# A change to a kernel

A Trainium2 kernel in Tile for eight cores. Each change is traced through the code before it is run; then its result is given, and at the end why.

## The inputs

From the reference program:

~~~python
kernel_name = 'mk_seq_postln_d1_jaxref_r8_7a7bdb'
~~~

The reference program's inputs, by name, type and shape, before any split over the cores:

~~~text
L0_attn_x: bfloat16 [4, 1024, 128]
L0_attn_time_decay: bfloat16 [128]
L0_attn_time_first: bfloat16 [128]
L0_attn_time_mix_k: bfloat16 [1, 1, 128]
L0_attn_time_mix_v: bfloat16 [1, 1, 128]
L0_attn_time_mix_r: bfloat16 [1, 1, 128]
L0_attn_W_key: bfloat16 [128, 128]
L0_attn_W_value: bfloat16 [128, 128]
L0_attn_W_receptance: bfloat16 [128, 128]
L0_attn_W_output: bfloat16 [128, 128]
L0_ffn_centroids: bfloat16 [8, 128]
L0_ffn_routing_bias: bfloat16 [8]
L0_ffn_Wfc_r: bfloat16 [8, 512, 128]
L0_ffn_Wproj_r: bfloat16 [8, 128, 512]
L0_ffn_Wfc_sh: bfloat16 [2, 512, 128]
L0_ffn_Wproj_sh: bfloat16 [2, 128, 512]
~~~

## The kernel

This version passes the check below.

~~~python
import concourse.bass as bass
import concourse.tile as tile
from concourse import mybir
BF = mybir.dt.bfloat16
F32 = mybir.dt.float32
I32 = mybir.dt.int32
ALU = mybir.AluOpType
ACT = mybir.ActivationFunctionType
ENG = mybir.EngineType
ALL8 = ("core_a", "core_b", "hbm")
GROUPS = [list(range(8))]
T = 512
NG = 4
C = 128
NC = T // C
RCLAMP = 40.0
def input_shard_spec():
    return {
        "L0_attn_x": (("core_a", "core_b"), None, None),
        "L0_ffn_Wfc_r": (ALL8, None, None),
        "L0_ffn_Wproj_r": (ALL8, None, None),
        "L0_ffn_Wfc_sh": (None, ALL8, None),
        "L0_ffn_Wproj_sh": (None, None, ALL8),
    }
def kernel(tc, ins, outs):
    nc = tc.nc
    V, S, P_, G = nc.vector, nc.scalar, nc.tensor, nc.gpsimd
    out = outs[0]
    x = ins["L0_attn_x"]
    def vec(n):
        t = ins["L0_attn_" + n]
        v = t[0, 0, :] if len(t.shape) == 3 else t[:]
        return v.rearrange("(p o) -> p o", o=1)
    with (
        tc.sbuf_pool(name="const", bufs=1) as cp,
        tc.sbuf_pool(name="work", bufs=1) as wp,
        tc.sbuf_pool(name="hbuf", bufs=4) as hb_pool,
        tc.sbuf_pool(name="small", bufs=2) as sp,
        tc.psum_pool(name="pup", bufs=3) as pu,
        tc.psum_pool(name="pone", bufs=5) as po,
        tc.manual_schedule(engines={ENG.PE, ENG.DVE, ENG.Activation, ENG.Pool, ENG.SP}),
    ):
        def const(shape, dt, name):
            return cp.tile(shape, dt, name=name)
        def one(shape, dt, name):
            return po.tile(shape, dt, name=name, tag="one")
        def upt(shape, dt, name):
            return pu.tile(shape, dt, name=name, tag="up")
        x0 = const([128, NG, 128], BF, "x0")
        x1h = const([128, NG, 128], BF, "x1h")
        wraw = const([128, 4, 128], BF, "wraw")
        vecs = {n: const([128, 1], BF, n) for n in ("time_decay", "time_first", "time_mix_k", "time_mix_v", "time_mix_r")}
        pidt = const([128, 1], I32, "pidt")
        fraw = const([128, 5, 128], BF, "fraw")
        praw = const([128, 5, 128], BF, "praw")
        craw = const([8, 128], BF, "craw")
        biasb = const([128, 8], BF, "biasb")
        ident = const([128, 128], BF, "ident")
        identf = const([128, 128], F32, "identf")
        ramp = const([128, T], F32, "ramp")
        epsb = const([128, 1], F32, "epsb")
        mhalf = const([128, 1], F32, "mhalf")
        S.dma_start(out=x0[:], in_=x[0, 0:T, :].rearrange("(p g) c -> p g c", g=NG))
        nc.sync.dma_start(out=wraw[:, 0, :], in_=ins["L0_attn_W_key"][:, :])
        nc.sync.dma_start(out=vecs["time_decay"][:], in_=vec("time_decay"))
        nc.sync.dma_start(out=vecs["time_mix_k"][:], in_=vec("time_mix_k"))
        S.dma_start(out=x1h[:], in_=x[0, T : 2 * T, :].rearrange("(p g) c -> p g c", g=NG))
        S.preload_act_table_set("natural_log_exp_and_others")
        G.memset(ident[:], 0.0)
        G.affine_select(
            out=ident[:], in_=ident[:], compare_op=ALU.not_equal, fill=1.0, base=0,
            pattern=[[-1, 128]], channel_multiplier=1,
        )
        G.dma_start(out=pidt[:], in_=nc.partition_id_tensor[:, :].partition_broadcast(128))
        G.iota(ramp[:], [[-1, T]], base=T - 1, channel_multiplier=0, allow_small_or_imprecise_dtypes=True)
        G.dma_start(out=fraw[:, 0:4, :], in_=ins["L0_ffn_Wfc_r"][0].rearrange("(k p) d -> p k d", p=128))
        G.dma_start(out=fraw[:, 4, :], in_=ins["L0_ffn_Wfc_sh"][:, :, :].rearrange("n f d -> (n f) d"))
        G.dma_start(
            out=praw[:, 4, :].rearrange("d (n f) -> d n f", n=2),
            in_=ins["L0_ffn_Wproj_sh"][:, :, :].rearrange("n d f -> d n f"),
        )
        nc.sync.dma_start(out=wraw[:, 1, :], in_=ins["L0_attn_W_value"][:, :])
        nc.sync.dma_start(out=vecs["time_mix_v"][:], in_=vec("time_mix_v"))
        nc.sync.dma_start(out=vecs["time_first"][:], in_=vec("time_first"))
        nc.sync.dma_start(out=praw[:, 0:4, :], in_=ins["L0_ffn_Wproj_r"][0].rearrange("d (k f) -> d k f", k=4))
        nc.sync.dma_start(out=wraw[:, 2, :], in_=ins["L0_attn_W_receptance"][:, :])
        nc.sync.dma_start(out=vecs["time_mix_r"][:], in_=vec("time_mix_r"))
        nc.sync.dma_start(out=wraw[:, 3, :], in_=ins["L0_attn_W_output"][:, :])
        G.dma_start(out=craw[:], in_=ins["L0_ffn_centroids"][:, :])
        G.dma_start(
            out=biasb[:], in_=ins["L0_ffn_routing_bias"][:].rearrange("(o e) -> o e", o=1).partition_broadcast(128)
        )
        xpT = const([128, T + 1], BF, "xpT")
        xoT = const([128, T + 1], BF, "xoT")
        dz = const([128, T], BF, "dz")
        V.memset(dz[:], 0.0)
        V.memset(xpT[:, 0:1], 0.0)
        V.memset(epsb[:], 1e-5)
        V.memset(mhalf[:], -0.5)
        spin = upt([128, T], F32, "spin")
        def warm(n):
            for _ in range(n):
                P_.matmul(spin[:], dz[:, 0:128], dz[:], start=True, stop=True)
        G.memset(identf[:], 0.0)
        G.affine_select(
            out=identf[:], in_=identf[:], compare_op=ALU.not_equal, fill=1.0, base=0,
            pattern=[[-1, 128]], channel_multiplier=1,
        )
        mixf = {n: const([128, 2], F32, "mixf" + n) for n in "kvr"}
        def mix(n, eng):
            eng.tensor_copy(mixf[n][:, 0:1], vecs["time_mix_" + n][:])
            eng.tensor_scalar(mixf[n][:, 1:2], vecs["time_mix_" + n][:], -1.0, 1.0, op0=ALU.mult, op1=ALU.add)
        w1 = {n: const([128, 128], BF, "w1" + n) for n in "kvr"}
        w2 = {n: const([128, 128], BF, "w2" + n) for n in "kvr"}
        wo = const([128, 128], BF, "wo")
        def wtrans(i, name):
            tp = one([128, 128], BF, "tpw" + name)
            P_.transpose(tp[:], wraw[:, i, :], ident[:])
            return tp
        def wscale(n, tp, eng):
            for w, i in ((w1, 0), (w2, 1)):
                if eng is V:
                    V.tensor_scalar(w[n][:], tp[:], mixf[n][:, i : i + 1], None, op0=ALU.mult)
                else:
                    S.activation(w[n][:], tp[:], ACT.Copy, scale=mixf[n][:, i : i + 1])
        def proj(n, src, name):
            ps = one([128, T], F32, name)
            P_.matmul(ps[:], w1[n][:], src[:, 1 : T + 1], start=True, stop=False)
            P_.matmul(ps[:], w2[n][:], src[:, 0:T], start=False, stop=True)
            return ps
        def untok(dst, tp):
            S.copy(dst[:, 1:].rearrange("c (p g) -> c p g", g=NG), tp[:].rearrange("c (g p) -> c p g", g=NG))
        f = const([128, 1], F32, "f")
        nf = const([128, 1], F32, "nf")
        ob = const([128, 1], F32, "ob")
        fi = const([128, 1], I32, "fi")
        i0 = const([128, 128], BF, "i0")
        i1 = const([128, 128], BF, "i1")
        wcol = const([128, 1], F32, "wcol")
        rampw = const([128, T], F32, "rampw")
        warm(6)
        tpx = upt([128, T], BF, "tpx")
        for g in range(NG):
            P_.transpose(tpx[:, g * 128 : (g + 1) * 128], x0[:, g, :], ident[:])
        tpk = wtrans(0, "k")
        S.activation(wcol[:], vecs["time_decay"][:], ACT.Exp)
        untok(xpT, tpx)
        V.tensor_scalar(fi[:], pidt[:], 1, None, op0=ALU.bitwise_and)
        V.tensor_copy(f[:], fi[:])
        V.tensor_scalar(wcol[:], wcol[:], -1.0, None, op0=ALU.mult)
        V.tensor_scalar(i1[:], ident[:], f[:], None, op0=ALU.mult)
        V.tensor_tensor(i0[:], ident[:], i1[:], op=ALU.subtract)
        mix("k", V)
        wscale("k", tpk, V)
        V.tensor_scalar(nf[:], f[:], -1.0, None, op0=ALU.mult)
        V.tensor_scalar(ob[:], f[:], -1.0, 1e38, op0=ALU.add, op1=ALU.mult)
        V.tensor_scalar(xoT[:, 0:1], xpT[:, T : T + 1], f[:], None, op0=ALU.mult)
        S.activation(rampw[:], ramp[:], ACT.Identity, scale=wcol[:])
        txo = upt([128, T], F32, "txo")
        for g in range(NG):
            P_.matmul(txo[:, g * 128 : (g + 1) * 128], x0[:, g, :], i0[:], start=True, stop=False)
            P_.matmul(txo[:, g * 128 : (g + 1) * 128], x1h[:, g, :], i1[:], start=False, stop=True)
        untok(xoT, txo)
        kp = proj("k", xpT, "kp")
        tpv = wtrans(1, "v")
        tpr = wtrans(2, "r")
        mix("v", G)
        wscale("v", tpv, V)
        zn = wp.tile([128, T], F32, name="zn")
        noend = const([128, 1], F32, "noend")
        O = wp.tile([128, T + 1], F32, name="O")
        V.tensor_tensor_reduce(
            out=zn[:], in0=kp[:], in1=rampw[:], scale=-1.0, scalar=3e38, op0=ALU.add, op1=ALU.min, accum_out=noend[:]
        )
        V.tensor_scalar(O[:, 0:1], noend[:], nf[:], ob[:], op0=ALU.mult, op1=ALU.add)
        ez = wp.tile([128, T], F32, name="ez")
        qe = const([128, 1], F32, "qe")
        pe = const([128, 1], F32, "pe")
        S.activation(ez[:], zn[:], ACT.Exp, scale=-1.0, bias=noend[:], accum_out=qe[:])
        k = proj("k", xoT, "k")
        mix("r", G)
        wscale("r", tpr, S)
        wmine = const([128, 10, 128], BF, "wmine")
        wsh = const([128, 8, 2, 128], BF, "wsh")
        wrf = const([128, 8, 4, 128], BF, "wrf")
        wrp = const([128, 8, 4, 128], BF, "wrp")
        tpf = upt([128, 5, 128], BF, "tpf")
        for i in range(5):
            P_.transpose(tpf[:, i, :], fraw[:, (i + 4) % 5, :], ident[:])
        tpq = upt([128, 5, 128], BF, "tpq")
        for i in range(5):
            P_.transpose(tpq[:, i, :], praw[:, (i + 4) % 5, :], ident[:])
        vp = proj("v", xpT, "vp")
        v = proj("v", xoT, "v")
        r = proj("r", xoT, "r")
        S.copy(wmine[:, 0, :], tpf[:, 0, :])
        S.copy(wmine[:, 1, :], tpq[:, 0, :])
        S.copy(wmine[:, 2:6, :], tpf[:, 1:5, :])
        S.activation(wmine[:, 6:10, :], tpq[:, 1:5, :], ACT.Copy, scale=0.5)
        with tc.collective(replica_groups=GROUPS, shared_outs=[wsh[:], wrf[:], wrp[:]], sems=3) as cc:
            incs = []
            for s_, (dst, lo, hi) in zip(cc.sems, ((wsh, 0, 2), (wrf, 2, 6), (wrp, 6, 10))):
                incs.append(cc.remote_dma_broadcast_einops(
                    dst[:].rearrange("p r k f -> p r (k f)"),
                    wmine[:, lo:hi, :].rearrange("p k f -> p (k f)"),
                    remote_sem=s_, repeat="R p f -> S p R f",
                ))
            for s_, inc, dst in zip(cc.sems, incs, (wsh, wrf, wrp)):
                cc.wait_inc(s_, inc, acquire=[dst[:]])
        uw = const([128, 1], F32, "uw")
        rlim = const([128, 1], F32, "rlim")
        d = wp.tile([128, T], F32, name="d")
        dpos = wp.tile([128, T], F32, name="dpos")
        dneg = wp.tile([128, T], F32, name="dneg")
        dlim = wp.tile([128, T], F32, name="dlim")
        A2 = wp.tile([128, T], F32, name="A2")
        B2 = wp.tile([128, T], BF, name="B2")
        R = wp.tile([128, T], BF, name="R")
        Q = wp.tile([128, T + 1], F32, name="Q")
        P = wp.tile([128, T + 1], F32, name="P")
        vs = wp.tile([128, T], BF, name="vs")
        er = wp.tile([128, T], F32, name="er")
        Bv = wp.tile([128, T], BF, name="Bv")
        num = wp.tile([128, T], F32, name="num")
        den = wp.tile([128, T], F32, name="den")
        lnd = wp.tile([128, T], F32, name="lnd")
        rec = wp.tile([128, T], F32, name="rec")
        rw = wp.tile([128, T], BF, name="rw")
        V.tensor_add(uw[:], vecs["time_first"][:], wcol[:])
        V.tensor_scalar(rlim[:], uw[:], -1.0, RCLAMP, op0=ALU.mult, op1=ALU.add)
        def stab(lo, hi):
            stab1(lo, hi)
            stab2(lo, hi)
        def stab1(lo, hi):
            s, s1 = slice(lo, hi), slice(lo + 1, hi + 1)
            V.tensor_tensor_scan(
                O[:, s1], wcol[:].to_broadcast([128, hi - lo]), k[:, s], O[:, lo : lo + 1], op0=ALU.add, op1=ALU.max
            )
        def stab2(lo, hi):
            s = slice(lo, hi)
            V.scalar_tensor_tensor(d[:, s], O[:, s], wcol[:], k[:, s], op0=ALU.add, op1=ALU.subtract, reverse1=True)
            V.tensor_scalar(dneg[:, s], d[:, s], 0.0, None, op0=ALU.min)
            V.tensor_scalar(dpos[:, s], d[:, s], 0.0, None, op0=ALU.max)
            V.tensor_scalar(dlim[:, s], d[:, s], rlim[:], None, op0=ALU.min)
            S.activation(B2[:, s], dneg[:, s], ACT.Exp)
            S.activation(A2[:, s], dpos[:, s], ACT.Exp, scale=-1.0)
            S.activation(R[:, s], dlim[:, s], ACT.Exp, bias=uw[:])
        def wkvp(lo, hi):
            s = slice(lo, hi)
            G.tensor_mul(Bv[:, s], B2[:, s], vs[:, s])
            G.tensor_mul(num[:, s], R[:, s], vs[:, s])
        def wkv1(c, act):
            s, s1, c0 = slice(c * C, (c + 1) * C), slice(c * C + 1, (c + 1) * C + 1), slice(c * C, c * C + 1)
            V.tensor_tensor_scan(Q[:, s1], A2[:, s], B2[:, s], Q[:, c0], op0=ALU.mult, op1=ALU.add)
            V.tensor_tensor_scan(P[:, s1], A2[:, s], Bv[:, s], P[:, c0], op0=ALU.mult, op1=ALU.add)
            V.tensor_add(den[:, s], R[:, s], Q[:, s])
            (V if act else G).tensor_add(num[:, s], num[:, s], P[:, s])
            if act:
                G.tensor_mul(num[:, s], num[:, s], sr0[:])
            else:
                V.scalar_tensor_tensor(den[:, s], er[:, s], 1.0, den[:, s], op0=ALU.add, op1=ALU.mult)
        def wkv2(c, act):
            s = slice(c * C, (c + 1) * C)
            if act:
                S.activation(lnd[:, s], den[:, s], ACT.Ln)
                S.activation(rec[:, s], lnd[:, s], ACT.Exp, scale=-1.0)
            else:
                V.reciprocal(rec[:, s], den[:, s])
        def wkv3(c):
            s = slice(c * C, (c + 1) * C)
            V.tensor_mul(rw[:, s], num[:, s], rec[:, s])
        S.copy(vs[:], v[:])
        S.activation(er[:], r[:], ACT.Exp, scale=-1.0)
        stab(0, C)
        ep0 = wp.tile([128, C], F32, name="ep0")
        sr0 = wp.tile([128, C], F32, name="sr0")
        V.tensor_scalar(ep0[:], er[:, 0:C], 1e18, 1.0, op0=ALU.min, op1=ALU.add)
        S.activation(ep0[:], ep0[:], ACT.Ln)
        S.activation(sr0[:], ep0[:], ACT.Exp, scale=-1.0)
        zj = wp.tile([128, T], F32, name="zj")
        V.scalar_tensor_tensor(zj[:], ez[:], 1.0, vp[:], op0=ALU.mult, op1=ALU.mult, accum_out=pe[:])
        V.tensor_scalar(Q[:, 0:1], qe[:], f[:], None, op0=ALU.mult)
        V.tensor_scalar(P[:, 0:1], pe[:], f[:], None, op0=ALU.mult)
        tpo = wtrans(3, "o")
        cps = one([128, 8], BF, "cps")
        P_.transpose(cps[:], craw[:], ident[0:8, 0:8])
        centT = const([128, 8], F32, "centT")
        wkvp(0, C)
        wkv1(0, True)
        S.copy(wo[:], tpo[:])
        S.copy(centT[:], cps[:])
        wkv2(0, True)
        stab1(C, T)
        wkv3(0)
        warm(8)
        biasf = const([128, 8], F32, "biasf")
        V.tensor_copy(biasf[:], biasb[:])
        gath = const([128, NC, 8, 128], BF, "gath")
        x1 = [const([128, 128], F32, f"x1_{c}") for c in range(NC)]
        x1T = [const([128, 128], BF, f"x1T_{c}") for c in range(NC)]
        x1Tf = [const([128, 128], F32, f"x1Tf_{c}") for c in range(NC)]
        acc = [const([128, 128], F32, f"acc_{c}") for c in range(NC)]
        cws = [const([128, 8], F32, f"cw_{c}") for c in range(NC)]
        outt = [const([128, 128], BF, f"outt_{c}") for c in range(NC)]
        def ln_mv(tag):
            return sp.tile([128, 2], F32, name="mv" + tag, tag="mv")
        def ln_stats(src, mv, tag):
            st = sp.tile([128, 6], F32, name="st" + tag, tag="st")
            V.bn_stats(st[:], src)
            V.bn_aggr(mv[:], st[:])
        def ln_rstd(mv, tag, act):
            rs = sp.tile([128, 2], F32, name="rs" + tag, tag="rs")
            if act:
                S.activation(rs[:, 0:1], mv[:, 1:2], ACT.Ln, bias=epsb[:])
                S.activation(rs[:, 1:2], rs[:, 0:1], ACT.Exp, scale=-0.5)
            else:
                V.tensor_scalar(rs[:, 0:1], mv[:, 1:2], 1e-5, None, op0=ALU.add)
                G.tensor_tensor(rs[:, 1:2], rs[:, 0:1], mhalf[:], op=ALU.pow)
            return rs
        def ln_norm(dst, src, mv, rs):
            V.tensor_scalar(dst, src, mv[:, 0:1], rs[:, 1:2], op0=ALU.subtract, op1=ALU.mult)
        live = {}
        def pre0(c):
            zp = one([128, 128], F32, f"zp{c}")
            P_.matmul(zp[:], xoT[:, 1 + c * C : 1 + (c + 1) * C], ident[:], start=True, stop=False)
            P_.matmul(zp[:], rw[:, c * C : (c + 1) * C], wo[:], start=False, stop=True)
            return zp, ln_mv(f"a{c}")
        def pre1(c):
            zp, mv = pre0(c)
            ln_stats(zp[:], mv, f"a{c}")
            rs = ln_rstd(mv, f"a{c}", False)
            live["pre", c] = (zp, mv, rs)
        def pre2(c, between=None):
            zp, mv, rs = live.pop(("pre", c))
            ln_norm(x1[c][:], zp[:], mv, rs)
            if between:
                between()
            xtp = one([128, 128], F32, f"xtp{c}")
            P_.transpose(xtp[:], x1[c][:], identf[:])
            V.tensor_copy(x1T[c][:], xtp[:])
            V.tensor_copy(x1Tf[c][:], xtp[:])
        def route1(c):
            rp = one([128, 8], F32, f"rp{c}")
            P_.matmul(rp[:], x1Tf[c][:], centT[:], start=True, stop=True)
            th = sp.tile([128, 8], F32, name=f"th{c}", tag="th")
            S.activation(th[:], rp[:], ACT.Tanh, scale=0.5)
            bal = sp.tile([128, 8], F32, name=f"bal{c}", tag="bal")
            V.tensor_tensor(bal[:], rp[:], biasf[:], op=ALU.add)
            m8 = sp.tile([128, 8], F32, name=f"m8{c}", tag="m8")
            V.max(m8[:], bal[:])
            sel = sp.tile([128, 8], F32, name=f"sel{c}", tag="sel")
            V.tensor_scalar(sel[:], bal[:], m8[:, 1:2], None, op0=ALU.is_ge)
            sth = sp.tile([128, 8], F32, name=f"sth{c}", tag="sth")
            ts = sp.tile([128, 1], F32, name=f"ts{c}", tag="ts")
            V.tensor_tensor_reduce(
                out=sth[:], in0=sel[:], in1=th[:], scale=-0.25, scalar=0.0, op0=ALU.mult, op1=ALU.add, accum_out=ts[:]
            )
            live["route", c] = (th, sel, ts)
        def route2(c):
            th, sel, ts = live.pop(("route", c))
            t2 = sp.tile([128, 8], F32, name=f"t2{c}", tag="t2")
            S.activation(t2[:], th[:], ACT.Tanh, scale=0.5, bias=ts[:])
            V.scalar_tensor_tensor(cws[c][:], t2[:], 1.0, sel[:], op0=ALU.add, op1=ALU.mult)
        units = [(c, u) for c in range(NC) for u in range(10)]
        def up(i):
            c, u = units[i]
            ps = upt([128, 4, C], F32, "up")
            for q in range(4):
                w = wsh[:, u * 4 + q, 0, :] if u < 2 else wrf[:, u - 2, q, :]
                P_.matmul(ps[:, q, :], w, x1T[c][:], start=True, stop=True)
            live["ps", i] = ps
        def gelu(i):
            hb = hb_pool.tile([128, 4, C], BF, name="hb", tag="hb")
            S.activation(hb[:], live.pop(("ps", i))[:], ACT.Gelu)
            live["hb", i] = hb
        def groups(c):
            return [(0, 4), (4, 2), (6, 1), (7, 1)] if c == NC - 1 else [(0, 4), (4, 4)]
        def down(i):
            c, u = units[i]
            hb = live.pop(("hb", i))
            if u < 2:
                if u == 0:
                    live["accp"] = one([128, 128], F32, f"accp{c}")
                accp = live["accp"]
                for q in range(4):
                    P_.matmul(accp[:], hb[:, q, :], wsh[:, u * 4 + q, 1, :], start=(u == 0 and q == 0), stop=(u == 1 and q == 3))
                if u == 1:
                    V.scalar_tensor_tensor(acc[c][:], x1[c][:], 2.0, accp[:], op0=ALU.mult, op1=ALU.add)
                return
            e = u - 2
            for e0, n in groups(c):
                if e0 <= e < e0 + n:
                    break
            if e == e0:
                live["pd"] = one([128, n, 128], F32, "pd")
            pd = live["pd"]
            for q in range(4):
                P_.matmul(pd[:, e - e0, :], hb[:, q, :], wrp[:, e, q, :], start=(q == 0), stop=(q == 3))
            if e != e0 + n - 1:
                return
            if n == 1:
                V.scalar_tensor_tensor(
                    acc[c][:], pd[:, 0, :], cws[c][:, e : e + 1], acc[c][:], op0=ALU.mult, op1=ALU.add
                )
                return
            prod = hb_pool.tile([128, 4, 128], F32, name="prod", tag="prod")
            V.tensor_tensor(
                prod[:, 0:n, :], pd[:], cws[c][:, e0 : e0 + n].unsqueeze(2).to_broadcast([128, n, 128]), op=ALU.mult
            )
            if n == 4:
                G.tensor_add(prod[:, 0:2, :], prod[:, 0:2, :], prod[:, 2:4, :])
            G.tensor_add(prod[:, 0, :], prod[:, 0, :], prod[:, 1, :])
            G.tensor_add(acc[c][:], acc[c][:], prod[:, 0, :])
        def fin1(c):
            mv = ln_mv(f"b{c}")
            ln_stats(acc[c][:], mv, f"b{c}")
            rs = ln_rstd(mv, f"b{c}", False)
            live["fin", c] = (mv, rs)
        def fin2(c):
            mv, rs = live.pop(("fin", c))
            ln_norm(outt[c][:], acc[c][:], mv, rs)
            with tc.collective(replica_groups=GROUPS, shared_outs=[gath[:, c]], sems=1) as cc:
                (rs_,) = cc.sems
                inc = cc.remote_dma_broadcast_einops(gath[:, c], outt[c][:], remote_sem=rs_, repeat="R p f -> S p R f")
                cc.wait_inc(rs_, inc, acquire=[gath[:, c]])
            o4 = out[:, :, :].rearrange("b (s c p) d -> c p (b s) d", p=C, s=2)
            nc.sync.dma_start(out=o4[c], in_=gath[:, c])
        s_ = slice(C, T)
        zp, mv = pre0(0)
        V.scalar_tensor_tensor(d[:, s_], O[:, s_], wcol[:], k[:, s_], op0=ALU.add, op1=ALU.subtract, reverse1=True)
        ln_stats(zp[:], mv, "a0")
        rs = ln_rstd(mv, "a0", True)
        live["pre", 0] = (zp, mv, rs)
        warm(6)
        V.tensor_scalar(dneg[:, s_], d[:, s_], 0.0, None, op0=ALU.min)
        V.tensor_scalar(dpos[:, s_], d[:, s_], 0.0, None, op0=ALU.max)
        S.activation(B2[:, s_], dneg[:, s_], ACT.Exp)
        S.activation(A2[:, s_], dpos[:, s_], ACT.Exp, scale=-1.0)
        pre2(0, lambda: V.tensor_scalar(dlim[:, s_], d[:, s_], rlim[:], None, op0=ALU.min))
        S.activation(R[:, s_], dlim[:, s_], ACT.Exp, bias=uw[:])
        S.preload_act_table_set("gelu_and_others")
        wkvp(C, 2 * C)
        wkvp(2 * C, T)
        up(0)
        up(1)
        wkv1(1, False)
        wkv2(1, False)
        wkv3(1)
        for i in range(len(units)):
            c, u = units[i]
            last = c == NC - 1
            gelu(i)
            if u == 1:
                route2(c)
            if i + 2 < len(units):
                up(i + 2)
            down(i)
            if u == 0:
                route1(c)
            if not last:
                if u == (3 if c == 0 else 1):
                    pre1(c + 1)
                if u == (5 if c == 0 else 3):
                    pre2(c + 1)
                if u == 6 and c + 2 < NC:
                    wkv1(c + 2, False)
                    wkv2(c + 2, False)
                    wkv3(c + 2)
            if u == 2 and c > 0:
                fin1(c - 1)
            if u == 4 and c > 0:
                fin2(c - 1)
        fin1(NC - 1)
        fin2(NC - 1)
~~~

## The check

Each version is built for the chip and then run in the instruction-level simulator with its race detector on. The run must end, and the outputs must be finite and agree with the reference within bounds. A version can fail by a data race, a semaphore race, a deadlock, NaN or inf, wrong values, a read of memory that it has not written, or a refusal by the build. The simulator fills memory that was never written with NaN and refuses most reads of bytes that still belong to an earlier tile. Tile gives a tile its slot at its first write; tiles of one tag take their slots in the order in which the code first writes them, while other ready work may be reordered; a deadlock over slots is found when the kernel is built.

## Change 1, to the kernel above

~~~diff
--- before.py
+++ after.py
@@ -59,6 +59,7 @@
         identf = const([128, 128], F32, "identf")
         ramp = const([128, T], F32, "ramp")
         epsb = const([128, 1], F32, "epsb")
+        oneb = const([128, 1], F32, "oneb")
         mhalf = const([128, 1], F32, "mhalf")
         S.dma_start(out=x0[:], in_=x[0, 0:T, :].rearrange("(p g) c -> p g c", g=NG))
         nc.sync.dma_start(out=wraw[:, 0, :], in_=ins["L0_attn_W_key"][:, :])
@@ -96,6 +97,7 @@
         V.memset(dz[:], 0.0)
         V.memset(xpT[:, 0:1], 0.0)
         V.memset(epsb[:], 1e-5)
+        V.memset(oneb[:], 1.0)
         V.memset(mhalf[:], -0.5)
         spin = upt([128, T], F32, "spin")
         def warm(n):
@@ -138,7 +140,7 @@
         i1 = const([128, 128], BF, "i1")
         wcol = const([128, 1], F32, "wcol")
         rampw = const([128, T], F32, "rampw")
-        warm(6)
+        warm(5)
         tpx = upt([128, T], BF, "tpx")
         for g in range(NG):
             P_.transpose(tpx[:, g * 128 : (g + 1) * 128], x0[:, g, :], ident[:])
@@ -147,9 +149,9 @@
         untok(xpT, tpx)
         V.tensor_scalar(fi[:], pidt[:], 1, None, op0=ALU.bitwise_and)
         V.tensor_copy(f[:], fi[:])
-        V.tensor_scalar(wcol[:], wcol[:], -1.0, None, op0=ALU.mult)
         V.tensor_scalar(i1[:], ident[:], f[:], None, op0=ALU.mult)
         V.tensor_tensor(i0[:], ident[:], i1[:], op=ALU.subtract)
+        V.tensor_scalar(wcol[:], wcol[:], -1.0, None, op0=ALU.mult)
         mix("k", V)
         wscale("k", tpk, V)
         V.tensor_scalar(nf[:], f[:], -1.0, None, op0=ALU.mult)
@@ -164,8 +166,13 @@
         kp = proj("k", xpT, "kp")
         tpv = wtrans(1, "v")
         tpr = wtrans(2, "r")
+        k = proj("k", xoT, "k")
         mix("v", G)
-        wscale("v", tpv, V)
+        mix("r", G)
+        wrT = const([128, 128], BF, "wrT")
+        S.copy(wrT[:], tpr[:])
+        G.tensor_scalar(w1["r"][:], wrT[:], mixf["r"][:, 0:1], None, op0=ALU.mult)
+        G.tensor_scalar(w2["r"][:], wrT[:], mixf["r"][:, 1:2], None, op0=ALU.mult)
         zn = wp.tile([128, T], F32, name="zn")
         noend = const([128, 1], F32, "noend")
         O = wp.tile([128, T + 1], F32, name="O")
@@ -176,10 +183,6 @@
         ez = wp.tile([128, T], F32, name="ez")
         qe = const([128, 1], F32, "qe")
         pe = const([128, 1], F32, "pe")
-        S.activation(ez[:], zn[:], ACT.Exp, scale=-1.0, bias=noend[:], accum_out=qe[:])
-        k = proj("k", xoT, "k")
-        mix("r", G)
-        wscale("r", tpr, S)
         wmine = const([128, 10, 128], BF, "wmine")
         wsh = const([128, 8, 2, 128], BF, "wsh")
         wrf = const([128, 8, 4, 128], BF, "wrf")
@@ -190,12 +193,10 @@
         tpq = upt([128, 5, 128], BF, "tpq")
         for i in range(5):
             P_.transpose(tpq[:, i, :], praw[:, (i + 4) % 5, :], ident[:])
-        vp = proj("v", xpT, "vp")
-        v = proj("v", xoT, "v")
-        r = proj("r", xoT, "r")
         S.copy(wmine[:, 0, :], tpf[:, 0, :])
+        S.copy(wmine[:, 2:6, :], tpf[:, 1:5, :])
+        S.activation(ez[:], zn[:], ACT.Exp, scale=-1.0, bias=noend[:], accum_out=qe[:])
         S.copy(wmine[:, 1, :], tpq[:, 0, :])
-        S.copy(wmine[:, 2:6, :], tpf[:, 1:5, :])
         S.activation(wmine[:, 6:10, :], tpq[:, 1:5, :], ACT.Copy, scale=0.5)
         with tc.collective(replica_groups=GROUPS, shared_outs=[wsh[:], wrf[:], wrp[:]], sems=3) as cc:
             incs = []
@@ -227,6 +228,10 @@
         rec = wp.tile([128, T], F32, name="rec")
         rw = wp.tile([128, T], BF, name="rw")
         V.tensor_add(uw[:], vecs["time_first"][:], wcol[:])
+        wscale("v", tpv, V)
+        v = proj("v", xoT, "v")
+        vp = proj("v", xpT, "vp")
+        r = proj("r", xoT, "r")
         V.tensor_scalar(rlim[:], uw[:], -1.0, RCLAMP, op0=ALU.mult, op1=ALU.add)
         def stab(lo, hi):
             stab1(lo, hi)
@@ -269,18 +274,19 @@
         def wkv3(c):
             s = slice(c * C, (c + 1) * C)
             V.tensor_mul(rw[:, s], num[:, s], rec[:, s])
-        S.copy(vs[:], v[:])
-        S.activation(er[:], r[:], ACT.Exp, scale=-1.0)
+        sA, sB = slice(0, C), slice(C, T)
+        S.copy(vs[:, sA], v[:, sA])
         stab(0, C)
-        ep0 = wp.tile([128, C], F32, name="ep0")
-        sr0 = wp.tile([128, C], F32, name="sr0")
-        V.tensor_scalar(ep0[:], er[:, 0:C], 1e18, 1.0, op0=ALU.min, op1=ALU.add)
-        S.activation(ep0[:], ep0[:], ACT.Ln)
-        S.activation(sr0[:], ep0[:], ACT.Exp, scale=-1.0)
         zj = wp.tile([128, T], F32, name="zj")
         V.scalar_tensor_tensor(zj[:], ez[:], 1.0, vp[:], op0=ALU.mult, op1=ALU.mult, accum_out=pe[:])
         V.tensor_scalar(Q[:, 0:1], qe[:], f[:], None, op0=ALU.mult)
         V.tensor_scalar(P[:, 0:1], pe[:], f[:], None, op0=ALU.mult)
+        r0 = wp.tile([128, C], F32, name="r0")
+        sr0 = wp.tile([128, C], F32, name="sr0")
+        V.tensor_scalar(r0[:], r[:, sA], -41.0, None, op0=ALU.max)
+        S.activation(r0[:], r0[:], ACT.Exp, scale=-1.0)
+        S.activation(r0[:], r0[:], ACT.Ln, bias=oneb[:])
+        S.activation(sr0[:], r0[:], ACT.Exp, scale=-1.0)
         tpo = wtrans(3, "o")
         cps = one([128, 8], BF, "cps")
         P_.transpose(cps[:], craw[:], ident[0:8, 0:8])
@@ -292,7 +298,9 @@
         wkv2(0, True)
         stab1(C, T)
         wkv3(0)
-        warm(8)
+        S.activation(er[:, sB], r[:, sB], ACT.Exp, scale=-1.0)
+        S.copy(vs[:, sB], v[:, sB])
+        warm(12)
         biasf = const([128, 8], F32, "biasf")
         V.tensor_copy(biasf[:], biasb[:])
         gath = const([128, NC, 8, 128], BF, "gath")
@@ -325,27 +333,33 @@
             P_.matmul(zp[:], xoT[:, 1 + c * C : 1 + (c + 1) * C], ident[:], start=True, stop=False)
             P_.matmul(zp[:], rw[:, c * C : (c + 1) * C], wo[:], start=False, stop=True)
             return zp, ln_mv(f"a{c}")
-        def pre1(c):
-            zp, mv = pre0(c)
+        def pre_a(c):
+            live["pre", c] = pre0(c)
+        def pre_b(c):
+            zp, mv = live["pre", c]
             ln_stats(zp[:], mv, f"a{c}")
-            rs = ln_rstd(mv, f"a{c}", False)
-            live["pre", c] = (zp, mv, rs)
-        def pre2(c, between=None):
+            live["pre", c] = (zp, mv, ln_rstd(mv, f"a{c}", c == 0))
+        def pre_c(c):
             zp, mv, rs = live.pop(("pre", c))
             ln_norm(x1[c][:], zp[:], mv, rs)
-            if between:
-                between()
+        def pre_d(c):
             xtp = one([128, 128], F32, f"xtp{c}")
             P_.transpose(xtp[:], x1[c][:], identf[:])
+            live["xtp", c] = xtp
+        def pre_e(c):
+            xtp = live.pop(("xtp", c))
             V.tensor_copy(x1T[c][:], xtp[:])
             V.tensor_copy(x1Tf[c][:], xtp[:])
-        def route1(c):
+        def route_a(c):
             rp = one([128, 8], F32, f"rp{c}")
             P_.matmul(rp[:], x1Tf[c][:], centT[:], start=True, stop=True)
+            live["rp", c] = rp
+        def route_b(c):
+            rp = live.pop(("rp", c))
             th = sp.tile([128, 8], F32, name=f"th{c}", tag="th")
-            S.activation(th[:], rp[:], ACT.Tanh, scale=0.5)
             bal = sp.tile([128, 8], F32, name=f"bal{c}", tag="bal")
             V.tensor_tensor(bal[:], rp[:], biasf[:], op=ALU.add)
+            S.activation(th[:], rp[:], ACT.Tanh, scale=0.5)
             m8 = sp.tile([128, 8], F32, name=f"m8{c}", tag="m8")
             V.max(m8[:], bal[:])
             sel = sp.tile([128, 8], F32, name=f"sel{c}", tag="sel")
@@ -356,11 +370,14 @@
                 out=sth[:], in0=sel[:], in1=th[:], scale=-0.25, scalar=0.0, op0=ALU.mult, op1=ALU.add, accum_out=ts[:]
             )
             live["route", c] = (th, sel, ts)
-        def route2(c):
-            th, sel, ts = live.pop(("route", c))
+        def route_c(c):
+            th, sel, ts = live["route", c]
             t2 = sp.tile([128, 8], F32, name=f"t2{c}", tag="t2")
             S.activation(t2[:], th[:], ACT.Tanh, scale=0.5, bias=ts[:])
-            V.scalar_tensor_tensor(cws[c][:], t2[:], 1.0, sel[:], op0=ALU.add, op1=ALU.mult)
+            live["t2", c] = t2
+        def route_d(c):
+            th, sel, ts = live.pop(("route", c))
+            V.scalar_tensor_tensor(cws[c][:], live.pop(("t2", c))[:], 1.0, sel[:], op0=ALU.add, op1=ALU.mult)
         units = [(c, u) for c in range(NC) for u in range(10)]
         def up(i):
             c, u = units[i]
@@ -373,8 +390,10 @@
             hb = hb_pool.tile([128, 4, C], BF, name="hb", tag="hb")
             S.activation(hb[:], live.pop(("ps", i))[:], ACT.Gelu)
             live["hb", i] = hb
+        def accinit(c):
+            V.scalar_tensor_tensor(acc[c][:], x1[c][:], 2.0, live["accp"][:], op0=ALU.mult, op1=ALU.add)
         def groups(c):
-            return [(0, 4), (4, 2), (6, 1), (7, 1)] if c == NC - 1 else [(0, 4), (4, 4)]
+            return [(e, 1) for e in range(8)] if c == NC - 1 else [(0, 4), (4, 4)]
         def down(i):
             c, u = units[i]
             hb = live.pop(("hb", i))
@@ -384,8 +403,6 @@
                 accp = live["accp"]
                 for q in range(4):
                     P_.matmul(accp[:], hb[:, q, :], wsh[:, u * 4 + q, 1, :], start=(u == 0 and q == 0), stop=(u == 1 and q == 3))
-                if u == 1:
-                    V.scalar_tensor_tensor(acc[c][:], x1[c][:], 2.0, accp[:], op0=ALU.mult, op1=ALU.add)
                 return
             e = u - 2
             for e0, n in groups(c):
@@ -398,17 +415,18 @@
                 P_.matmul(pd[:, e - e0, :], hb[:, q, :], wrp[:, e, q, :], start=(q == 0), stop=(q == 3))
             if e != e0 + n - 1:
                 return
-            if n == 1:
-                V.scalar_tensor_tensor(
-                    acc[c][:], pd[:, 0, :], cws[c][:, e : e + 1], acc[c][:], op0=ALU.mult, op1=ALU.add
-                )
-                return
+            live["pd", c, e0] = pd
+        def combine1(c, e):
+            V.scalar_tensor_tensor(
+                acc[c][:], live.pop(("pd", c, e))[:, 0, :], cws[c][:, e : e + 1], acc[c][:], op0=ALU.mult, op1=ALU.add
+            )
+        def combine(c, e0):
+            pd = live.pop(("pd", c, e0))
             prod = hb_pool.tile([128, 4, 128], F32, name="prod", tag="prod")
             V.tensor_tensor(
-                prod[:, 0:n, :], pd[:], cws[c][:, e0 : e0 + n].unsqueeze(2).to_broadcast([128, n, 128]), op=ALU.mult
+                prod[:], pd[:], cws[c][:, e0 : e0 + 4].unsqueeze(2).to_broadcast([128, 4, 128]), op=ALU.mult
             )
-            if n == 4:
-                G.tensor_add(prod[:, 0:2, :], prod[:, 0:2, :], prod[:, 2:4, :])
+            G.tensor_add(prod[:, 0:2, :], prod[:, 0:2, :], prod[:, 2:4, :])
             G.tensor_add(prod[:, 0, :], prod[:, 0, :], prod[:, 1, :])
             G.tensor_add(acc[c][:], acc[c][:], prod[:, 0, :])
         def fin1(c):
@@ -425,50 +443,96 @@
                 cc.wait_inc(rs_, inc, acquire=[gath[:, c]])
             o4 = out[:, :, :].rearrange("b (s c p) d -> c p (b s) d", p=C, s=2)
             nc.sync.dma_start(out=o4[c], in_=gath[:, c])
-        s_ = slice(C, T)
-        zp, mv = pre0(0)
-        V.scalar_tensor_tensor(d[:, s_], O[:, s_], wcol[:], k[:, s_], op0=ALU.add, op1=ALU.subtract, reverse1=True)
-        ln_stats(zp[:], mv, "a0")
-        rs = ln_rstd(mv, "a0", True)
-        live["pre", 0] = (zp, mv, rs)
-        warm(6)
-        V.tensor_scalar(dneg[:, s_], d[:, s_], 0.0, None, op0=ALU.min)
-        V.tensor_scalar(dpos[:, s_], d[:, s_], 0.0, None, op0=ALU.max)
-        S.activation(B2[:, s_], dneg[:, s_], ACT.Exp)
-        S.activation(A2[:, s_], dpos[:, s_], ACT.Exp, scale=-1.0)
-        pre2(0, lambda: V.tensor_scalar(dlim[:, s_], d[:, s_], rlim[:], None, op0=ALU.min))
-        S.activation(R[:, s_], dlim[:, s_], ACT.Exp, bias=uw[:])
+        pre_a(0)
+        V.scalar_tensor_tensor(d[:, sB], O[:, sB], wcol[:], k[:, sB], op0=ALU.add, op1=ALU.subtract, reverse1=True)
+        pre_b(0)
+        warm(7)
+        V.tensor_scalar(dneg[:, sB], d[:, sB], 0.0, None, op0=ALU.min)
+        V.tensor_scalar(dpos[:, sB], d[:, sB], 0.0, None, op0=ALU.max)
+        S.activation(B2[:, sB], dneg[:, sB], ACT.Exp)
+        S.activation(A2[:, sB], dpos[:, sB], ACT.Exp, scale=-1.0)
+        pre_c(0)
+        pre_d(0)
+        V.tensor_scalar(dlim[:, sB], d[:, sB], rlim[:], None, op0=ALU.min)
+        pre_e(0)
+        S.activation(R[:, sB], dlim[:, sB], ACT.Exp, bias=uw[:])
         S.preload_act_table_set("gelu_and_others")
-        wkvp(C, 2 * C)
-        wkvp(2 * C, T)
+        for c in range(1, NC):
+            wkvp(c * C, (c + 1) * C)
         up(0)
         up(1)
+        route_a(0)
         wkv1(1, False)
-        wkv2(1, False)
-        wkv3(1)
+        def hooks(c, u):
+            nxt, wk, prv = c + 1, c + 2, c - 1
+            if c == 0:
+                if u == 0:
+                    wkv2(1, False)
+                    route_b(0)
+                    wkv3(1)
+                if u == 1:
+                    accinit(0)
+                    pre_a(1)
+                if u == 2:
+                    pre_b(1)
+                    route_c(0)
+                if u == 3:
+                    route_d(0)
+                    pre_c(1)
+                if u == 4:
+                    pre_d(1)
+                if u == 5:
+                    pre_e(1)
+                    wkv1(2, False)
+                    combine(0, 0)
+                if u == 6:
+                    wkv2(2, False)
+                    wkv3(2)
+                if u == 8:
+                    route_a(1)
+                return
+            if u == 0:
+                if nxt < NC:
+                    pre_a(nxt)
+                combine(prv, 4)
+                route_b(c)
+            if u == 1:
+                if nxt < NC:
+                    pre_b(nxt)
+                accinit(c)
+            if u == 2:
+                route_c(c)
+                if wk < NC:
+                    wkv1(wk, False)
+            if u == 3:
+                route_d(c)
+                if nxt < NC:
+                    pre_c(nxt)
+            if u == 4:
+                if nxt < NC:
+                    pre_d(nxt)
+                fin1(prv)
+            if c == NC - 1 and u >= 4:
+                for e in {4: (0, 1), 5: (2, 3)}.get(u, (u - 2,)):
+                    combine1(c, e)
+            if u == 5:
+                if nxt < NC:
+                    pre_e(nxt)
+                if c < NC - 1:
+                    combine(c, 0)
+            if u == 6:
+                fin2(prv)
+                if wk < NC:
+                    wkv2(wk, False)
+                    wkv3(wk)
+            if u == 8 and nxt < NC:
+                route_a(nxt)
         for i in range(len(units)):
             c, u = units[i]
-            last = c == NC - 1
             gelu(i)
-            if u == 1:
-                route2(c)
             if i + 2 < len(units):
                 up(i + 2)
             down(i)
-            if u == 0:
-                route1(c)
-            if not last:
-                if u == (3 if c == 0 else 1):
-                    pre1(c + 1)
-                if u == (5 if c == 0 else 3):
-                    pre2(c + 1)
-                if u == 6 and c + 2 < NC:
-                    wkv1(c + 2, False)
-                    wkv2(c + 2, False)
-                    wkv3(c + 2)
-            if u == 2 and c > 0:
-                fin1(c - 1)
-            if u == 4 and c > 0:
-                fin2(c - 1)
+            hooks(c, u)
         fin1(NC - 1)
         fin2(NC - 1)
~~~

### Trace

Step 1, the hunks in order.
- Hunks 1 and 2: new const `oneb` [128,1] F32, set by `V.memset(oneb[:], 1.0)`.
- Hunk 3: `warm(6)` becomes `warm(5)` on `spin`.
- Hunk 4: negation of `wcol` moves after `i0`.
- Hunk 5: `k = proj(...)` and `mix("r", G)` move up; new `wrT`; w1r and w2r are scaled on Pool; the V scaling for "v" leaves this place.
- Hunks 6 and 7: old `ez`, `k`, `wscale("r")` and three projections removed; the `wmine` copies are reordered around `ez`.
- Hunk 8: `wscale("v", tpv, V)`, then v, vp, r projections, after `uw`.
- Hunk 9: `vs` split into sA and sB; `ep0` replaced by `r0`.
- Hunk 10: `er` and `vs` for sB; `warm(12)`.
- Hunks 11 to 15: pre, route, accinit and combine split; the last chunk uses eight groups of one.
- Hunk 16: new prologue and `hooks(c, u)`.

Step 2, `wcol`. Does any reader see the positive value? The S Exp writes it, V negates it in place, and `rampw`, which reads it as `scale=wcol[:]`, is still written later in the code. `uw` and the scan come later too. Tile derives the dependency from that order.

Step 3, receptance weights. `S.copy(wrT[:], tpr[:])` reads PSUM on ScalarE, and the two `G.tensor_scalar` read `wrT` and `mixf["r"]`, both SBUF, so Pool touches no PSUM. The Trainium skill's PSUM page forbids GpSimd any PSUM access, and this route respects it. `mix("r", G)` writes `mixf["r"]` before the scaling. `wrT` copies a bf16 transpose into bf16, so no value changes. `r = proj("r", ...)` comes after both writes.

Step 4, value weights. `wscale("v", tpv, V)` now follows `uw`, and `v` and `vp` follow it. On V before it stand the `zn` reduce (needs `kp` and `rampw`) and the `O` column; neither needs v. PE meets k, tpf, tpq, then v, so nothing here waits on itself.

Step 5, `ez` on S. Order: `wrT`, wmine 0, wmine 2:6, `ez`, wmine 1, wmine 6:10. `ez` needs `zn` from V, which needs `kp`; PE issued `kp` before k. All of `wmine` is written before the collective sends it: 0, 1, 2:6 and 6:10 cover ten slices.

Step 6, tag "one", five slots. Order of first writes: tpk, kp, tpv, tpr, k, v, vp, r, tpo, cps, zp0, xtp0, rp0, accp0.
- v is the sixth: tpk is freed by `wscale("k", tpk, V)`.
- vp takes kp's slot, freed by the `zn` reduce, which precedes `wscale("v")` on V.
- r takes tpv's or tpr's slot; tpo takes the other.
- At cps, are five held? k is read as late as the sB `d`; v until `S.copy(vs[:, sB], v[:, sB])`; r until the sB `er`; tpo until `S.copy(wo...)`. That is four. The fifth, vp, ends with `zj`, placed before cps in the code.

Would a strict ring give cps the slot of k? In a ring cps (tenth) would wait for k (fifth). S would stall in `S.copy(centT...)` before `wkv2(0, True)`, and V could not reach the sB `d`. However, Tile allocates from a free pool, and vp's slot is free by then. `zj` needs `ez` and vp, neither behind cps. The margin is one slot, and it is enough.

Step 7, zp0 onward. tpo and cps end with `wo` and `centT`, so zp0 has room. `pre_c(0)` ends zp0, `pre_e(0)` ends xtp0. rp0 lives from `route_a(0)` to `route_b(0)` at u=0.

Step 8, slots in the loop.
- c=0: u=0 holds rp0 and accp0; u=1 ends accp0 in `accinit(0)` and opens zp1; u=2 opens pd(0), held to u=5; zp1 ends at u=3; xtp1 spans u=4 and u=5. Three at most.
- u=6 opens pd(4), held into c=1; u=8 opens rp1. At c=1, u=0: pd, rp1, accp1, zp2, four.
- c=3: pd0, pd1, pd2 by u=4, then `combine1` for 0 and 1; u=5 opens pd3 and combines 2 and 3; afterwards one per unit. No deadlock appears.

Tag "up": spin, tpx, txo, tpf, tpq. tpf reuses tpx, tpq reuses txo; up(0) and up(1) need tpf and tpq, both read out by S early. `warm(7)` is the last use of spin, so up(2) has its slot or that of a gelu'd tile.

Step 9, `live` keys and readiness.
- `combine(c, 0)` at u=5 follows `down` for e=3, which stored `("pd", c, 0)`. `combine(prv, 4)` at the next u=0 follows u=9.
- `combine1` for c=3 covers 0,1 / 2,3 / 4 / 5 / 6 / 7, each popped once and stored by then.
- `cws[3]` is written by `route_d(3)` at u=3 and `acc[3]` by `accinit(3)` at u=1, both before u=4.
- `fin1(prv)` at u=4 follows `combine(prv, 4)`.

Step 10, chunk inputs. rw for chunk 1 is written at c=0 u=0 and read by `pre_a(1)` at u=1. Chunk 2: `wkv1` at u=5, `wkv3` at u=6, `pre_a(2)` at c=1 u=0. Chunk 3: c=1 u=2 and u=6, then c=2 u=0. The state columns of Q and P advance in order. `x1T[1]` is written at u=5, and up(10) issues at i=8; the same spacing holds later.

Step 11, partial buffers. `er` now lacks columns 0 to 127. Are they read? Only `wkv1(c, False)` reads `er`, with c at least 1, so from column 128. `vs` sA feeds `wkvp(0, C)`, and sB is copied before the later `wkvp`.

Step 12, `r0`. max(r, -41), exp(-r) at most about 6.4e17, Ln with `bias=oneb[:]` gives ln(1+e), and Exp of its negative is the sigmoid. The old clamp was 1e18, so the ranges match. `sr0` is written before `wkv1(0, True)` reads it. All of it, and the sB `er`, precedes the gelu table preload; in the loop S runs Gelu and Tanh, no Exp.

Step 13, two engines on r's bank: V reads sA, S reads sB. The skill's PSUM page makes even read against read a collision in one bank and quadrant. Here Tile serializes any same-bank pair of two engines within a tensor, so the reads do not overlap.

Step 14, small pool with two slots per tag. mv a(c+1) spans u=1 to u=3, mv b(c-1) spans u=4 to u=6; rs likewise. sel spans u=0 to u=3 of one c, th and ts u=0 to u=2. No tag needs a third slot.

Step 15, weighing. No fault was found. The riskiest new access is the write of cps with k, v, r and tpo still held; it is closed by `zj`, the last reader of vp, standing before it. The forecast is a pass, with the leftover risk in slot handling and in builder rules not printed.

Verdict before the run: it passes the check (chance of passing: 85 in 100).

### Result

The version passed the check.

## Why change 1 passed

A near version read memory that it had not written, or went out of bounds:

~~~text
concourse.bass_interp.WorkerFailure: Worker process crashed during simulation: 1 (exit code 1), 2 (exit code 1), 3 (exit code 1), 4 (exit code 1), 5 (exit code 1), 6 (exit code 1), 7 (exit code 1), 8 (exit code 1)
Worker 1 raised RuntimeError: Attempt to read data for sbuf tensor cw_3_386 (id: 101) accessed memory that's uninitialized
(The other workers' errors are in this exception's `raised`, and on stderr.)
~~~

From that version to this one:

~~~diff
--- before.py
+++ after.py
@@ -416,10 +416,9 @@
             if e != e0 + n - 1:
                 return
-            if n == 1:
-                V.scalar_tensor_tensor(
-                    acc[c][:], pd[:, 0, :], cws[c][:, e : e + 1], acc[c][:], op0=ALU.mult, op1=ALU.add
-                )
-                return
             live["pd", c, e0] = pd
+        def combine1(c, e):
+            V.scalar_tensor_tensor(
+                acc[c][:], live.pop(("pd", c, e))[:, 0, :], cws[c][:, e : e + 1], acc[c][:], op0=ALU.mult, op1=ALU.add
+            )
         def combine(c, e0):
             pd = live.pop(("pd", c, e0))
@@ -514,4 +513,7 @@
                     pre_d(nxt)
                 fin1(prv)
+            if c == NC - 1 and u >= 4:
+                for e in {4: (0, 1), 5: (2, 3)}.get(u, (u - 2,)):
+                    combine1(c, e)
             if u == 5:
                 if nxt < NC:
~~~

The riskiest place is the last chunk's combine. `groups(3)` now yields eight groups of one, so each expert's result could be consumed as soon as its own `down` ends. `cws[3]` is written only by `route_d(3)`, called from `hooks` at u=3, and the loop calls `down(i)` before `hooks(c, u)`.

In the near version `down` held the `if n == 1:` branch. At c=3, u=2 (e=0) it read `cws[c][:, e : e + 1]` before any line had written it, and at u=3 (e=1) `down` again ran ahead of `route_d(3)`. The message names exactly that tile, `cw_3_386`, as uninitialized.

The passing version stores `live["pd", c, e0] = pd` and reads in `combine1`, guarded by `if c == NC - 1 and u >= 4:`. `route_d(3)` has then been issued at u=3, and `accinit(3)` at u=1 has written `acc[3]`. The map `{4: (0, 1), 5: (2, 3)}` takes up the delayed experts.

The original was safe because `route2(c)` ran at u=1 and its first group of four was combined only at u=5.

The deciding rule is the check's own, shown by the message: unwritten memory may as a rule not be read. Tile follows the order in which the code writes and reads; a write issued later cannot supply an earlier read.

On a chip. No chip run of this version is shown, and a pass in the simulator leaves that open.

The trace in hindsight. Step 9 decided it: "`cws[3]` is written by `route_d(3)` at u=3 and `acc[3]` by `accinit(3)` at u=1, both before u=4", which is the point on which the near version failed.

Step 14 is false for one chunk: "mv a(c+1) spans u=1 to u=3". At c=0, `pre_b(1)` stands at u=2, so that span is u=2 to u=3; two slots still suffice.

The other counts hold on recount: four slots of tag "one" held when cps is written, four at c=1, u=0, three groups open at c=3, u=4, and exp(41) near 6.4e17.

Step 6 rested on allocation from a free pool. The pass shows that this build found no slot deadlock.

To carry over. When a consumer is regrouped so that it can fire earlier in a software-pipelined loop, check for the first trip of the smallest group that every operand, here the routing weights, is written by an earlier call, counting the order of calls within one iteration.
